# A change to a kernel

A Trainium2 kernel in raw Bass. Each change is traced through the code before it is run; then its result is given, and at the end why.

## The inputs

From the reference program:

~~~python
kernel_name = 'mk_decoder_preln_d1_seqx_r4_3db0e2'
~~~

The reference program's inputs, by name, type and shape:

~~~text
x: float32 [8, 512, 512]
ctx_2048: float32 [8, 64, 512]
itok_BxS_0_1023: int32 [8, 512]
L0_attn_wq: float32 [512, 512]
L0_attn_wk: float32 [512, 256]
L0_attn_wv: float32 [512, 256]
L0_attn_wo: float32 [512, 512]
L0_xattn_W_kvc: float32 [512, 128]
L0_xattn_W_dq: float32 [512, 192]
L0_xattn_W_uq: float32 [192, 2048]
L0_xattn_W_qr: float32 [192, 1024]
L0_xattn_W_uk: float32 [128, 2048]
L0_xattn_W_kr: float32 [128, 64]
L0_xattn_W_uv: float32 [128, 2048]
L0_xattn_W_o: float32 [2048, 512]
L0_ffn_w_gate: float32 [2048, 512]
L0_ffn_w_up: float32 [2048, 512]
L0_ffn_w_down: float32 [512, 2048]
~~~

## The kernel

This version passes the check below. Parts that the changes do not touch are left out, as marked.

~~~python
from contextlib import ExitStack
import concourse.bass as bass
from concourse import mybir
P = 128
F32 = mybir.dt.float32
F32R = mybir.dt.float32r
BF16 = mybir.dt.bfloat16
F8 = mybir.dt.float8e4
I32 = mybir.dt.int32
ALU = mybir.AluOpType
ACT = mybir.ActivationFunctionType
AX = mybir.AxisListType
B, S, D = 8, 512, 512
NT = S // P
KC = D // P
H, G, HD = 16, 8, 32
LK, KVC, QC, R = 64, 128, 192, 64
QC1 = QC - P
HP = H // 2
F = 2048
FC = F // P
FG = F // 512
EPS = 1e-5
NEG = -1e30
MAGIC = 12582912.0
SELF_SCALE = float(HD) ** -0.5
X_SCALE = float(P + R) ** -0.5
C512 = float(D) ** -0.5
C2048 = float(F) ** -0.5
NCOPY = 6
PER = dict(
    x_in=16, seg_in=16, stack=3 * NCOPY * 16, rows_in=64, v_in=16, ak_in=48, store0=32, store1=32,
# ... lines 33 to 43 left out
def block_kernel(nc, x, seg, ctxT, wq, wk, wv, wo, wkvc, wdq, wuqT, wqr, wukT, wkr2, wkrs2, wuvT, wox,
                 gateT, upT, downT, had, rope, krope, iota, ident, out):
    ctx = ExitStack()
    with ctx:
        base = 16512
        at_byte = [base]
        def place(name, shape, dt, offset=None):
            size = 1
            for n in shape[1:]:
                size *= n
            size *= {F32: 4, F32R: 4, I32: 4, BF16: 2, F8: 1}[dt]
            if offset is None:
                offset = at_byte[0]
                at_byte[0] += (size + 31) // 32 * 32
            return nc.alloc_sbuf_tensor_at(name, shape, dt, offset=offset)
        wq_sb = place("wq_sb", [P, KC, D], F32)
        wk_sb = place("wk_sb", [P, KC, G * HD], F32)
        wv_sb = place("wv_sb", [P, KC, G * HD], F32)
        wo_sb = place("wo_sb", [P, KC, D], F32)
        wdq_sb = place("wdq_sb", [P, KC, QC], F32)
        wqr0 = place("wqr0", [P, H * R], F32)
        wqr1 = place("wqr1", [QC1, H * R], F32)
        had_sb = place("had_sb", [P, KC, D], F32R)
        ffn_at = at_byte[0]
        gate_w = place("gate_w", [P, KC, F], F8)
        up_w = place("up_w", [P, KC, F], F8)
        down_w = place("down_w", [P, FC, D], F8)
        rope_sb = place("rope_sb", [P, 4, S], F32)
        ident_f = place("ident_f", [P, P], F32)
        ident_b = place("ident_b", [P, P], BF16)
        iota_sb = place("iota_sb", [P, LK], F32)
# ... lines 75 to 77 left out
        xcur_at = at_byte[0]
        xcur = place("xcur", [P, NT, D], F32)
        had_in = place("had_in", [P, KC, D], F32, xcur_at)
        xin_at = at_byte[0]
        xin = place("xin", [P, NT, D], F32)
# ... lines 83 to 98 left out
        wsum = place("wsum", [P, 3], F32)
        wsc = place("wsc", [P, 3], F32)
        wthr = place("wthr", [P, 6], F32)
        ones = place("ones", [P, P], F32, ones_at)
        arena = at_byte[0]
        A_ROPE, A_Q = arena, arena + 16384
        A_K = A_Q + 32768
        A_V = A_K + 16384
        A_P = A_V + 4 * (G * P + 32) * 4
        A_XT = A_P + 16384
        A_XN = A_XT + 8192
        A_RC = A_XN + 4096
# ... lines 111 to 145 left out
        wox_sb = place("wox_sb", [P, H, D], F32, arena)
        nn = place("nn", [P, H, D], F32, arena + 32768)
        wukT_sb = place("wukT_sb", [P, H, KVC], F32, arena + 65536)
        wuqT_sb = place("wuqT_sb", [P, H, QC], F32, arena + 73728)
        wuvT_sb = place("wuvT_sb", [P, H, KVC], F32, arena + 86016)
        mt = place("mt", [P, H, QC], F32, arena + 94208)
        kd_all = place("kd_all", [P, B, 2, P], F32, arena + 106496)
        ast0 = place("ast0", [P, B, H, LK], F32, arena)
        ast1 = place("ast1", [QC1, B, H, LK], F32, arena + 32768)
        vst = place("vst", [P, 4, D], F32, ffn_at)
        ktmp = place("ktmp", [P, 4, D], F32, ffn_at + 8192)
        ctxT_sb = place("ctxT_sb", [P, KC, D], F32, xcur_at)
        wkvc_sb = place("wkvc_sb", [P, KC, KVC], F32, xin_at)
        kvT = place("kvT", [P, B * LK], F32, xin_at + 2048)
        wkr_sb = place("wkr_sb", [P, 2, P], F32, xin_at + 4096)
        krope_sb = place("krope_sb", [P, 4, LK], F32, xin_at + 5120)
        wst = [place(f"wst{n}", [P, KC * F], F32, arena + 32768 * n) for n in range(3)]
        wlow = place("wlow", [P, KC * F], BF16, arena + 98304)
        ps = ctx.enter_context(nc.psum_tensor("ps", [P, 8, 512], F32))
        v_dram = nc.dram_tensor("v_scratch", [B, H, LK, D], F32, kind="Internal").ap()
        a0_dram = nc.dram_tensor("a0_scratch", [B, P, H * LK], F32, kind="Internal").ap()
        a1_dram = nc.dram_tensor("a1_scratch", [B, QC1, H * LK], F32, kind="Internal").ap()
        k_dram = nc.dram_tensor("k_scratch", [B, P, 2 * P], F32, kind="Internal").ap()
        sems = {n: ctx.enter_context(nc.semaphore(n)) for n in PER}
        def psem(name):
            return ctx.enter_context(nc.semaphore(name))
        in_weights, in_kv, in_ffn, in_const = psem("in_weights"), psem("in_kv"), psem("in_ffn"), psem("in_const")
        p_ps, p_act, p_dve, p_ffn_ps = psem("p_ps"), psem("p_act"), psem("p_dve"), psem("p_ffn_ps")
        p_vstore = [psem(f"p_vstore{n}") for n in range(4)]
        p_store = psem("p_store")
        ffn_step, p_const, kv_done = psem("ffn_step"), psem("p_const"), psem("kv_done")
        p_kzero, ffn_done, vw_const, vw_zero = psem("p_kzero"), psem("ffn_done"), psem("vw_const"), psem("vw_zero")
        passed, in_had, had_ready = psem("passed"), psem("in_had"), psem("had_ready")
        def at(name, i, k):
            return i * PER[name] + (PER[name] + k)
        def apart(eng):
            eng.sem_inc(passed, 1)
        block = ctx.enter_context(nc.Block())
        @block.sync
        def _(sp):
            for name in PER:
                sp.sem_inc(sems[name], PER[name])
            for dst, src in (
                (ctxT_sb[:, :, :], ctxT.rearrange("(c p) n -> p c n", p=P)),
                (wkvc_sb[:, :, :], wkvc.rearrange("(c p) n -> p c n", p=P)),
                (wkr_sb[:, 0, :], wkr2), (wkr_sb[:, 1, :], wkrs2),
                (krope_sb[:, :, :], krope), (ident_f[:, :], ident),
                (wukT_sb[:, :, :], wukT.rearrange("(h p) n -> p h n", p=P)),
                (wuqT_sb[:, :, :], wuqT.rearrange("(h p) n -> p h n", p=P)),
                (wuvT_sb[:, :, :], wuvT.rearrange("(h p) n -> p h n", p=P)),
                (wox_sb[:, :, :], wox.rearrange("(h p) n -> p h n", p=P)),
            ):
                sp.dma_start(dst, src).then_inc(in_kv, 16)
            for dst, src in (
                (wq_sb[:, :, :], wq.rearrange("(c p) n -> p c n", p=P)),
                (wk_sb[:, :, :], wk.rearrange("(c p) n -> p c n", p=P)),
                (wv_sb[:, :, :], wv.rearrange("(c p) n -> p c n", p=P)),
                (wo_sb[:, :, :], wo.rearrange("(c p) n -> p c n", p=P)),
                (wdq_sb[:, :, :], wdq.rearrange("(c p) n -> p c n", p=P)),
                (wqr0[:, :], wqr[0:P, :]), (wqr1[:, :], wqr[P:QC, :]),
                (rope_sb[:, :, :], rope), (iota_sb[:, :], iota),
            ):
                sp.dma_start(dst, src).then_inc(in_weights, 16)
            for n in range(4 * H):
                bp, h = n // H, n % H
                sp.wait_ge(p_dve if n % 2 else p_act, PV_DVE[n] if n % 2 else PV_ACT[n])
                sp.dma_start(v_dram[2 * bp:2 * bp + 2, h, :, :],
                             vst[:, n % 4, :]).then_inc(p_vstore[n % 4], 16)
            sp.wait_ge(kv_done, 2)
            sp.dma_start(a0_dram.rearrange("b p n -> p b n"),
                         ast0[:, :, :, :].rearrange("p b h k -> p b (h k)")).then_inc(p_store, 16)
            sp.dma_start(a1_dram.rearrange("b p n -> p b n"),
                         ast1[:, :, :, :].rearrange("p b h k -> p b (h k)")).then_inc(p_store, 16)
            sp.dma_start(k_dram.rearrange("b p n -> p b n"),
                         kd_all[:, :, :, :].rearrange("p b t n -> p b (t n)")).then_inc(p_store, 16)
            for n in range(4):
                sp.wait_ge(p_vstore[n], 16 * H)
            sp.wait_ge(p_store, 48)
            for n, w in enumerate((gateT.rearrange("(c p) n -> p c n", p=P), upT.rearrange("(c p) n -> p c n", p=P),
                                   downT.rearrange("(c p) n -> p c n", p=P))):
                sp.dma_start(wst[n][:, :].rearrange("p (c n) -> p c n", n=w.shape[2]), w).then_inc(in_ffn, 16)
            sp.dma_start(had_in[:, :, :], had.rearrange("(c p) n -> p c n", p=P)).then_inc(in_had, 16)
            sp.dma_start(xin[:, :, :], x[0, :, :].rearrange("(t p) d -> p t d", p=P)).then_inc(sems["x_in"], 16)
            def stack(i, j, ahead=0):
                dst = ks[:, :, :] if j == 0 else qs[:, G * (j - 1):G * j, :]
                kinds = (0, 0, 1) if j == 0 else (0, 1, 0)
                for kind in range(2):
                    name = "rope_l" if kind else "rope_h"
                    sp.wait_ge(sems[name], at(name, i, ahead * 6 + 2 * j + 2))
                    for c in range(3):
                        if kinds[c] != kind:
                            continue
                        for odd in range(2):
                            r0 = 32 * c + 16 * odd
                            sp.dma_start(dst[r0:r0 + 16, :, :].bitcast(F32),
                                         parts[:, 2 * kind + odd, :].bitcast(F32)).then_inc(sems["stack"], 16)
            stack(0, 0)
            stack(0, 1)
            def batch_row(i, more):
                def row(t):
                    return t[bass.ds(i, 1)]
# ... lines 247 to 261 left out
                sp.wait_ge(sems["st_ps"], at("st_ps", i, PER["st_ps"]))
                sp.dma_start(ak0[:, :], row(a0_dram).rearrange("o p n -> (o p) n")).then_inc(sems["ak_in"], 16)
                sp.dma_start(ak1[:, :], row(a1_dram).rearrange("o p n -> (o p) n")).then_inc(sems["ak_in"], 16)
                sp.dma_start(kd[:, :, :].rearrange("p t n -> p (t n)"),
                             row(k_dram).rearrange("o p n -> (o p) n")).then_inc(sems["ak_in"], 16)
                sp.wait_ge(sems["x1"], at("x1", i, PER["x1"]))
                sp.dma_start(xin[:, :, :], x[bass.ds(i + 1 if more else i, 1)].rearrange("o (t p) d -> p (o t) d", p=P)
                             ).then_inc(sems["x_in"], 16)
                for t in range(NT):
                    if t == NT - 1:
# ... lines 272 to 285 left out
        @block.tensor
        def _(pe):
            def prologue_bank(n):
                if n >= 8:
                    s, k = PJOBS[n - 8]
                    pe.wait_ge(p_act if s == "act" else p_dve, k)
                return n % 8
            pe.wait_ge(in_kv, 160)
            n = 0
            b_ = prologue_bank(n)
            for c in range(KC):
                mm = pe.matmul(ps[:, b_, :], wkvc_sb[:, c, :], ctxT_sb[:, c, :], start=c == 0, stop=c == KC - 1)
            mm.then_inc(p_ps, 1)
            n += 1
            pe.wait_ge(p_act, 1)
            for s in range(2):
                pe.matmul(ps[:, prologue_bank(n), :], wkr_sb[:, s, :], kvT[:, :], start=True, stop=True).then_inc(p_ps, 1)
                n += 1
            for h in range(H):
                pe.matmul(ps[:, prologue_bank(n), 0:QC], wukT_sb[:, h, :], wuqT_sb[:, h, :], start=True, stop=True
                          ).then_inc(p_ps, 1)
                n += 1
            for h in range(H):
                pe.matmul(ps[:, prologue_bank(n), :], wuvT_sb[:, h, :], wox_sb[:, h, :], start=True, stop=True
                          ).then_inc(p_ps, 1)
                n += 1
            pe.wait_ge(p_dve, NN_DVE)
            for m in range(4 * H):
                bp, h = m // H, m % H
                pe.matmul(ps[:, prologue_bank(n), :], kvT[:, bp * P:(bp + 1) * P], nn[:, h, :], start=True, stop=True
                          ).then_inc(p_ps, 1)
                n += 1
            for h in range(H):
                pe.matmul(ps[:, prologue_bank(n), :], mt[:, h, 0:P], kvT[:, :], start=True, stop=True).then_inc(p_ps, 1)
                n += 1
                pe.matmul(ps[0:QC1, prologue_bank(n), :], mt[:, h, P:QC], kvT[:, :], start=True, stop=True).then_inc(p_ps, 1)
                n += 1
            pe.wait_ge(ffn_step, 3)
            pe.wait_ge(p_const, 2)
            pe.matmul(ps[:, prologue_bank(n), 0:3], ones[:, :], wsum[:, :], start=True, stop=True).then_inc(p_ffn_ps, 1)
            pe.wait_ge(in_weights, 144)
            pe.wait_ge(ffn_done, 1)
            pe.wait_ge(vw_const, 1)
            pe.wait_ge(had_ready, 1)
            i = 0
            reader = {}
            def take(*banks):
                need = {}
                for b in banks:
                    if b in reader:
                        name, k = reader[b]
                        need[name] = max(need.get(name, k), k)
                for name, k in need.items():
                    pe.wait_ge(sems[name], at(name, i, k))
            def transposes_of_xn(n, b, ahead=0):
                pe.wait_ge(sems["xn"], at("xn", i, 12 * ahead + n + 1))
                take(b)
                for c in range(KC):
                    mm = pe.transpose(ps[:, b, c * P:(c + 1) * P], xn[:, n % 2, c * P:(c + 1) * P], ident_f[:, :])
                mm.then_inc(sems["xt_ps"], 1)
                reader[b] = ("xt", 12 * ahead + n + 1) if n < 8 else ("xt_lo", n - 7)
            def project(j, ahead=0):
                if j == 0:
                    pe.wait_ge(sems["xt"], at("xt", i, 12 * ahead + 4))
                for odd in range(2):
                    b = 2 + 2 * j + odd
                    take(b)
                    for c in range(KC):
                        w = wk_sb[:, c, odd * P:(odd + 1) * P] if j == 0 else \
                            wq_sb[:, c, (2 * j - 2 + odd) * P:(2 * j - 1 + odd) * P]
                        mm = pe.matmul(ps[:, b, :], w, xT[:, c, :], start=c == 0, stop=c == KC - 1)
                    mm.then_inc(sems["proj"], 1)
                    reader[b] = ("rope_m", 12 * ahead + 4 * j + 4)
            for t in range(NT):
                transposes_of_xn(t, t % 2)
            project(0)
            project(1)
            with pe.Fori(0, B) as i:
                reader.clear()
                reader.update({0: ("y", 0), 1: ("y", 0), 2: ("rope_m", 4), 3: ("rope_m", 4),
                               4: ("rope_m", 8), 5: ("rope_m", 8), 6: ("f2int", 0), 7: ("f2int", 0)})
# ... lines 367 to 630 left out
        def _(act):
            for n, (s, k) in enumerate(PJOBS):
                if s != "act":
                    continue
                act.wait_ge(p_ps, n + 1)
                if n == 0:
                    act.copy(kvT[:, :], ps[:, 0, :]).then_inc(p_act, 1)
                elif 3 <= n < 3 + H:
                    act.copy(mt[:, n - 3, :], ps[:, n % 8, 0:QC]).then_inc(p_act, 1)
                elif V0 <= n < A0:
                    m = n - V0
                    if m >= 4:
                        act.wait_ge(p_vstore[m % 4], 16 * (m // 4))
                    act.copy(vst[:, m % 4, :], ps[:, n % 8, :]).then_inc(p_act, 1)
                else:
                    h = (n - A0) // 2
                    act.copy(ast1[:, :, h, :], ps[0:QC1, n % 8, :].rearrange("p (b k) -> p b k", b=B)).then_inc(p_act, 1)
            act.wait_ge(p_act, NACT)
            act.sem_inc(kv_done, 1)
            act.wait_ge(in_kv, 160)
            act.copy(ident_b[:, :], ident_f[:, :]).then_inc(p_const, 1)
            act.wait_ge(in_had, 16)
            act.copy(had_sb[:, :, :], had_in[:, :, :]).then_inc(had_ready, 1)
            i = 0
            def evacuate_xt(n, b, out, ahead=0):
                act.wait_ge(sems["xt_ps"], at("xt_ps", i, 12 * ahead + n + 1))
                act.copy(out, ps[:, b, :].rearrange("p (c q) -> p c q", c=KC)).then_inc(sems["xt"], 1)
            def high_parts(j, ahead=0):
                if j < 2:
                    act.wait_ge(sems["rope_cv"], at("rope_cv", i, 4 * ahead + 2 * j + 2))
                else:
                    act.wait_ge(sems["rope_c"], at("rope_c", i, 2))
                if j:
                    act.wait_ge(sems["stack"], at("stack", i, 16 * NCOPY * (3 * ahead + j)))
                for odd in range(2):
                    act.copy(parts[:, odd, :], rot[:, 2 * odd, :]).then_inc(sems["rope_h"], 1)
            for t in range(NT):
                evacuate_xt(t, t % 2, xT[:, :, t * P:(t + 1) * P])
            high_parts(0)
            high_parts(1)
            with act.Fori(0, B) as i:
# ... lines 672 to 675 left out
                def maxima(hg):
                    act.wait_ge(sems["nmt_ps"], at("nmt_ps", i, hg + 1))
                    if hg:
                        act.wait_ge(sems["rows_in"], at("rows_in", i, 32))
                    act.copy(rows[:, :], ps[0:H, 0, :]).then_inc(sems["nmt"], 1)
                def exponentials(j):
                    act.wait_ge(sems["st_ps"], at("st_ps", i, j + 1))
# ... lines 683 to 699 left out
                for m, q in enumerate((qc0, qc1)):
                    act.wait_ge(sems["dq_ps"], at("dq_ps", i, m + 1))
                    act.copy(q[:, :], ps[0:q.shape[0], 6 + m, :]).then_inc(sems["qc"], 1)
                def cross_exp(t):
                    act.wait_ge(sems["centred"], at("centred", i, t + 1))
# ... lines 705 to 801 left out
                high_parts(1, 1)
        @block.vector
        def _(dve):
            dve.wait_ge(in_kv, 160)
            for n, (s, k) in enumerate(PJOBS):
                if s != "dve":
                    continue
                dve.wait_ge(p_ps, n + 1)
                if n in (1, 2):
                    b3 = ps[:, n, :].rearrange("p (b k) -> p b k", b=B)
                    for v in range(2):
                        tab = krope_sb[:, 2 * v + n - 1:2 * v + n, :].broadcast_to([P, B, LK])
                        last = dve.tensor_tensor(ktmp[:, 2 * v + n - 1, :].rearrange("p (b k) -> p b k", b=B), b3, tab,
                                                 ALU.mult)
                    last.then_inc(p_dve, 1)
                    if n == 2:
                        dve.wait_ge(p_dve, 2)
                        dve.wait_ge(p_kzero, 1)
                        for v in range(2):
                            for u in range(2):
                                q = slice(64 * u, 64 * u + 64)
                                last = dve.tensor_tensor(
                                    kd_all[q, :, v, q],
                                    ktmp[q, 2 * v, :].rearrange("p (b k) -> p b k", b=B),
                                    ktmp[q, 2 * v + 1, :].rearrange("p (b k) -> p b k", b=B), ALU.add)
                elif 3 + H <= n < V0:
                    dve.tensor_copy(nn[:, n - 3 - H, :], ps[:, n % 8, :]).then_inc(p_dve, 1)
                elif V0 <= n < A0:
                    m = n - V0
                    if m >= 4:
                        dve.wait_ge(p_vstore[m % 4], 16 * (m // 4))
                    dve.tensor_copy(vst[:, m % 4, :], ps[:, n % 8, :]).then_inc(p_dve, 1)
                else:
                    h = (n - A0) // 2
                    if h == 0:
                        dve.wait_ge(p_ps, A0)
                    dve.tensor_copy(ast0[:, :, h, :], ps[:, n % 8, :].rearrange("p (b k) -> p b k", b=B)).then_inc(p_dve, 1)
            dve.wait_ge(p_dve, NDVE)
            dve.sem_inc(kv_done, 1)
            dve.wait_ge(in_ffn, 48)
            for n in range(3):
                dve.tensor_reduce(wsum[:, n:n + 1], wst[n][:, :], AX.X, ALU.add, apply_absolute_value=True
                                  ).then_inc(ffn_step, 1)
            dve.wait_ge(p_ffn_ps, 1)
            dve.tensor_scalar(wsc[:, :], ps[:, NJOBS % 8, 0:3], 1.0 / (F * D), EPS, ALU.mult, ALU.max).then_inc(ffn_step, 1)
            dve.wait_ge(ffn_step, 4)
            dve.tensor_scalar(wthr[:, 0:3], wsc[:, :], 0.5, None, ALU.mult).then_inc(ffn_step, 1)
            dve.tensor_scalar(wthr[:, 3:6], wsc[:, :], -0.5, None, ALU.mult).then_inc(ffn_step, 1)
            for n, w in enumerate((gate_w, up_w, down_w)):
                dve.wait_ge(ffn_step, 6 + 2 * n)
                dve.tensor_scalar(wlow[:, :], wst[n][:, :], wthr[:, 3 + n:4 + n], None, ALU.is_lt).then_inc(ffn_step, 1)
                dve.wait_ge(ffn_step, 7 + 2 * n)
                dve.scalar_tensor_tensor(w[:, :, :].rearrange("p c n -> p (c n)"), wst[n][:, :], wthr[:, n:n + 1],
                                         wlow[:, :], ALU.is_gt, ALU.subtract, saturate=False).then_inc(ffn_step, 1)
            dve.wait_ge(ffn_step, 12)
            dve.sem_inc(ffn_done, 1)
            dve.wait_ge(in_weights, 144)
            i = 0
            steps = [0]
            def step(ins):
                steps[0] += 1
                ins.then_inc(sems["dve_step"], 1)
            def settle():
                dve.wait_ge(sems["dve_step"], at("dve_step", i, steps[0]))
            def ln_stats(n, src):
                step(dve.bn_stats(stats[:, n, :], src))
                settle()
                apart(dve)
                dve.bn_aggr(mv[:, n, :], stats[:, n, :]).then_inc(sems["mv"], 1)
            def ln_normalise(n, src, ahead=0):
                dve.wait_ge(sems["rstd"], at("rstd", i, 12 * ahead + n + 1))
                dve.wait_ge(sems["xt_ps"], at("xt_ps", i, 12 * ahead + n - 1))
                dve.tensor_scalar(xn[:, n % 2, :], src, mv[:, n, 0:1], rstd[:, n:n + 1], ALU.subtract, ALU.mult
                                  ).then_inc(sems["xn"], 1)
            def rotate(j, ahead=0):
                dve.wait_ge(sems["proj"], at("proj", i, 6 * ahead + 2 * j + 2))
                if j:
                    dve.wait_ge(sems["rope_l"], at("rope_l", i, 6 * ahead + 2 * j))
                for v in range(4):
                    dve.tensor_tensor(rot[:, v, :], ps[:, 2 + 2 * j + v % 2, :], rope_sb[:, (v + v // 2) % 2, :],
                                      ALU.mult).then_inc(sems["rope_m"], 1)
            def low_parts(j, ahead=0):
                for odd in range(2):
# ... lines 885 to 887 left out
            def combine(j, ahead=0):
                dve.wait_ge(sems["rope_m"], at("rope_m", i, 12 * ahead + 4 * j + 4))
                dve.tensor_tensor(rot[:, 0, :], rot[:, 0, :], rot[:, 1, :], ALU.subtract).then_inc(sems["rope_cv"], 1)
                dve.tensor_tensor(rot[:, 2, :], rot[:, 2, :], rot[:, 3, :], ALU.add).then_inc(sems["rope_cv"], 1)
            def first_stats(ahead=0):
                dve.wait_ge(sems["x_in"], at("x_in", i, 16 * ahead + 16))
                for t in range(NT):
                    ln_stats(t, xin[:, t, :])
            first_stats()
            for t in range(NT):
                ln_normalise(t, xin[:, t, :])
            for j in range(2):
                rotate(j)
                combine(j)
                low_parts(j)
            steps_before = steps[0]
            with dve.Fori(0, B) as i:
# ... lines 905 to 951 left out
                for t in range(NT):
                    dve.wait_ge(sems["wo_ps"], at("wo_ps", i, t + 1))
                    if t < 2:
                        dve.wait_ge(sems[f"store{t}"], at(f"store{t}", i, 0))
                    dve.tensor_tensor(xcur[:, t, :], ps[:, t, :], xin[:, t, :], ALU.add).then_inc(sems["x1"], 1)
                    dve.wait_ge(sems["x1"], at("x1", i, t + 1))
                    ln_stats(4 + t, xcur[:, t, :])
# ... lines 959 to 972 left out
                def mask_and_centre(t):
# ... lines 974 to 980 left out
                    dve.tensor_tensor(e, ps[:, b0:b0 + 2, :].rearrange("p b (h k) -> p (b h) k", k=LK),
                                      maskt[:, t:t + 1, :].broadcast_to([P, H, LK]), ALU.add).then_inc(sems["masked"], 1)
                    dve.wait_ge(sems["masked"], at("masked", i, t + 1))
                    step(dve.tensor_reduce(xmax[:, t, :], e, AX.X, ALU.max))
# ... lines 985 to 992 left out
                def residual2(t):
                    dve.wait_ge(sems["xo_ps"], at("xo_ps", i, t + 1))
                    dve.tensor_tensor(xcur[:, t, :], ps[:, 2 + t % 2, :], xcur[:, t, :], ALU.add).then_inc(sems["x2"], 1)
                def ffn_stats(t):
                    dve.wait_ge(sems["x2"], at("x2", i, t + 1))
                    ln_stats(8 + t, xcur[:, t, :])
                def ffn_ln(t):
                    ln_normalise(8 + t, xcur[:, t, :])
# ... lines 1001 to 1015 left out
                def ffn_scales(t):
                    dve.wait_ge(sems["had_ps"], at("had_ps", i, t + 1))
                    scales(fs, t, ps[:, ROT_BANK[t], :], C512, (0, 1)).then_inc(sems["fsc"], 1)
# ... lines 1019 to 1063 left out
                def ffn_scales2(t):
# ... lines 1065 to 1070 left out
                    settle()
                    scales(f2s, t, None, C2048, (2,)).then_inc(sems["f2sc"], 1)
                def ffn_int2(t):
                    for half in range(2):
# ... lines 1075 to 1081 left out
                def ffn_out(t):
                    dve.wait_ge(sems["down_ps"], at("down_ps", i, t + 1))
                    dve.scalar_tensor_tensor(xcur[:, t, :], ps[:, DOWN_BANK[t], :], f2s[:, t, 5:6], xcur[:, t, :],
                                             ALU.mult, ALU.add).then_inc(sems["y"], 1)
                rotate_queries(0)
                mask_and_centre(0)
# ... lines 1088 to 1154 left out
        def _(pool):
            pool.memset(mhalf[:, :], -0.5).then_inc(sems["pool_step"], 1)
            pool.memset(ones[:, :], 1.0).then_inc(p_const, 1)
            pool.memset(kd_all[:, :, :, :], 0.0).then_inc(p_kzero, 1)
            pool.wait_ge(ffn_done, 1)
            pool.memset(vw[:, :, :], 0.0).then_inc(vw_zero, 1)
            pool.wait_ge(vw_zero, 1)
            pool.memset(vw[:, :, 0:G * P].rearrange("p t (g c) -> p t g c", c=P)[:, :, :, 96:128], 1.0).then_inc(vw_const, 1)
            i = 0
            steps = [1]
            def step(ins):
                steps[0] += 1
                ins.then_inc(sems["pool_step"], 1)
            def settle():
                pool.wait_ge(sems["pool_step"], at("pool_step", i, steps[0]))
                apart(pool)
# ... lines 1171 to 1179 left out
            with pool.Fori(0, B) as i:
# ... lines 1181 to 1183 left out
                pool.tensor_tensor(rot[:, 0, :], rot[:, 0, :], rot[:, 1, :], ALU.subtract).then_inc(sems["rope_c"], 1)
                pool.tensor_tensor(rot[:, 2, :], rot[:, 2, :], rot[:, 3, :], ALU.add).then_inc(sems["rope_c"], 1)
                pool.wait_ge(sems["hidT_ps"], at("hidT_ps", i, 0))
                pool.wait_ge(sems["rope_c"], at("rope_c", i, 2))
# ... lines 1188 to 1198 left out
                for t in range(NT):
# ... lines 1200 to 1203 left out
                    if t < NT - 1:
                        step(last)
                        settle()
                last.then_inc(sems["maskt"], 1)
                for t in range(NT):
                    rsqrt(4 + t)
# ... lines 1210 to 1239 left out
MAX_AT = {j: (20 + j,) for j in range(12)}
MAX_JOBS = [(8 * (n // 16) + 2 * (n % 4), (n % 16) // 4, 2 * (n % 3) if n < 16 else 2 + 2 * (n % 2) if n < 20 else 0) for n in range(32)]
XT_BANK = [4, 6, 2, 0]
ROT_BANK = [5, 7, 3, 1]
INT_BANK = [4, 0, 0, 0]
GU_BANK = [[0, 2, 4, 6], [4, 6, 0, 2], [2, 4, 6, 0], [0, 2, 4, 6]]
HT_BANK = [4, 2, 2, 2]
DOWN_BANK = [2, 0, 0, 0]
V0 = 3 + 2 * H
A0 = V0 + 4 * H
NJOBS = A0 + 2 * H
def _jobs():
    jobs, count = [], {"act": 0, "dve": 0}
    for n in range(NJOBS):
        if n == 0 or 3 <= n < 3 + H:
            s = "act"
        elif n in (1, 2) or 3 + H <= n < V0:
            s = "dve"
        elif n < A0:
            s = "dve" if (n - V0) % 2 else "act"
        else:
            s = "act" if (n - A0) % 2 else "dve"
        count[s] += 1
        jobs.append((s, count[s]))
    return jobs, count
PJOBS, _COUNT = _jobs()
NACT, NDVE = _COUNT["act"], _COUNT["dve"]
NN_DVE = PJOBS[V0 - 1][1]
PV_ACT = {m: PJOBS[V0 + m][1] for m in range(4 * H)}
PV_DVE = PV_ACT
def _tables(np):
    f = np.float32
    had = np.array([[1.0]], f)
    while had.shape[0] < D:
        had = np.block([[had, had], [had, -had]]).astype(f)
    inv = (f(1.0) / np.power(f(10000.0), np.arange(0, HD, 2, dtype=f) / f(HD))).astype(f)
    ang = (np.arange(S, dtype=f)[:, None] * inv[None, :]).T.astype(f)
    selfrope = np.stack([np.cos(ang), np.sin(ang)]).repeat(8, axis=1)
    inv2 = (f(1.0) / np.power(f(10000.0), np.arange(R // 2, dtype=f) / f(R // 2))).astype(f)
    ang2 = (np.arange(S, dtype=f)[:, None] * inv2[None, :]).T.astype(f)
    xrope = np.tile(np.stack([np.cos(ang2), np.sin(ang2)]), (1, 4, 1))
    rope = np.concatenate([selfrope, xrope]).transpose(1, 0, 2).astype(f)
    c, s = np.cos(ang2[:, :LK]), np.sin(ang2[:, :LK])
    krope = np.stack([np.concatenate([c, c]), np.concatenate([-s, s]), np.concatenate([s, s]),
                      np.concatenate([c, -c])])
    krope = np.tile(krope, (1, 2, 1)).transpose(1, 0, 2).astype(f)
    iota = np.tile(np.arange(LK, dtype=f), (P, 1))
    return dict(had=had, rope=rope, krope=krope, iota=iota, ident=np.eye(P, dtype=f))
def kernel(x, ctx_2048, itok_BxS_0_1023, L0_attn_wq, L0_attn_wk, L0_attn_wv, L0_attn_wo, L0_xattn_W_kvc,
# ... lines 1289 to 1299 left out
        ctxT=a(ctx_2048).reshape(B * LK, D).T,
        wq=a(L0_attn_wq).reshape(D, 2, 8, HD // 2, 2).transpose(0, 1, 4, 3, 2).reshape(D, D),
        wk=a(L0_attn_wk).reshape(D, G, HD // 2, 2).transpose(0, 3, 2, 1).reshape(D, G * HD),
        wv=a(L0_attn_wv), wo=a(L0_attn_wo), wkvc=a(L0_xattn_W_kvc), wdq=a(L0_xattn_W_dq),
        wuqT=a(L0_xattn_W_uq).T, wqr=a(L0_xattn_W_qr), wukT=a(L0_xattn_W_uk).T,
        wkr2=np.concatenate([wkr, wkr], axis=1), wkrs2=np.concatenate([swapped, swapped], axis=1),
        wuvT=a(L0_xattn_W_uv).T, wox=a(L0_xattn_W_o),
        gateT=a(L0_ffn_w_gate).T, upT=a(L0_ffn_w_up).T, downT=a(L0_ffn_w_down).T,
# ... lines 1308 to 1311 left out
    for name, v in data.items():
        v = np.ascontiguousarray(v)
        arrays[f"in_{name}"] = v
        args[name] = nc.dram_tensor(f"in_{name}", v.shape, mybir.dt.from_np(v.dtype), kind="ExternalInput").ap()
    out = nc.dram_tensor("out_0", (B, S, D), F32, kind="ExternalOutput").ap()
# ... lines 1317 to 1320 left out
~~~

## The check

Each version is built for the chip and then run in the instruction-level simulator with its race detector on. The run must end, and the outputs must be finite and agree with the reference within bounds. A version can fail by a data race, a semaphore race, a deadlock, NaN or inf, wrong values, a read of memory that it has not written, or a refusal by the build. The simulator fills memory that was never written with NaN and refuses most reads of bytes that still belong to an earlier tile.

## Change 1, to the kernel above

~~~diff
--- before.py
+++ after.py
@@ -64,10 +64,10 @@
         wqr0 = place("wqr0", [P, H * R], F32)
         wqr1 = place("wqr1", [QC1, H * R], F32)
         had_sb = place("had_sb", [P, KC, D], F32R)
-        ffn_at = at_byte[0]
         gate_w = place("gate_w", [P, KC, F], F8)
         up_w = place("up_w", [P, KC, F], F8)
         down_w = place("down_w", [P, FC, D], F8)
+        rope_at = at_byte[0]
         rope_sb = place("rope_sb", [P, 4, S], F32)
         ident_f = place("ident_f", [P, P], F32)
         ident_b = place("ident_b", [P, P], BF16)
@@ -148,19 +148,19 @@
         wukT_sb = place("wukT_sb", [P, H, KVC], F32, arena + 65536)
         wuqT_sb = place("wuqT_sb", [P, H, QC], F32, arena + 73728)
         wuvT_sb = place("wuvT_sb", [P, H, KVC], F32, arena + 86016)
-        mt = place("mt", [P, H, QC], F32, arena + 94208)
-        kd_all = place("kd_all", [P, B, 2, P], F32, arena + 106496)
-        ast0 = place("ast0", [P, B, H, LK], F32, arena)
+        mt = place("mt", [P, H, QC], F32, arena + 98304)
+        kd_all = place("kd_all", [P, B, 2, P], F32, rope_at)
+        ast0 = place("ast0", [P, B, H, LK], F32, arena + 65536)
         ast1 = place("ast1", [QC1, B, H, LK], F32, arena + 32768)
-        vst = place("vst", [P, 4, D], F32, ffn_at)
-        ktmp = place("ktmp", [P, 4, D], F32, ffn_at + 8192)
+        vst = place("vst", [P, 4, D], F32, xcur_at)
+        ktmp = place("ktmp", [P, 4, D], F32, arena + 32768)
         ctxT_sb = place("ctxT_sb", [P, KC, D], F32, xcur_at)
         wkvc_sb = place("wkvc_sb", [P, KC, KVC], F32, xin_at)
-        kvT = place("kvT", [P, B * LK], F32, xin_at + 2048)
+        kvT = place("kvT", [P, B * LK], F32, base + 40960)
         wkr_sb = place("wkr_sb", [P, 2, P], F32, xin_at + 4096)
         krope_sb = place("krope_sb", [P, 4, LK], F32, xin_at + 5120)
-        wst = [place(f"wst{n}", [P, KC * F], F32, arena + 32768 * n) for n in range(3)]
-        wlow = place("wlow", [P, KC * F], BF16, arena + 98304)
+        wst = [place(f"wst{n}", [P, KC * F], F32, arena if n == 1 else base) for n in range(3)]
+        wlow = place("wlow", [P, KC * F], F8, base + 32768)
         ps = ctx.enter_context(nc.psum_tensor("ps", [P, 8, 512], F32))
         v_dram = nc.dram_tensor("v_scratch", [B, H, LK, D], F32, kind="Internal").ap()
         a0_dram = nc.dram_tensor("a0_scratch", [B, P, H * LK], F32, kind="Internal").ap()
@@ -169,11 +169,13 @@
         sems = {n: ctx.enter_context(nc.semaphore(n)) for n in PER}
         def psem(name):
             return ctx.enter_context(nc.semaphore(name))
-        in_weights, in_kv, in_ffn, in_const = psem("in_weights"), psem("in_kv"), psem("in_ffn"), psem("in_const")
+        in_ctx, in_mt, in_nn, in_qkv, in_weights = (psem(n) for n in ("in_ctx", "in_mt", "in_nn", "in_qkv", "in_weights"))
+        in_ffn = [psem(f"in_ffn{n}") for n in range(3)]
         p_ps, p_act, p_dve, p_ffn_ps = psem("p_ps"), psem("p_act"), psem("p_dve"), psem("p_ffn_ps")
         p_vstore = [psem(f"p_vstore{n}") for n in range(4)]
         p_store = psem("p_store")
-        ffn_step, p_const, kv_done = psem("ffn_step"), psem("p_const"), psem("kv_done")
+        ffn_step, p_const, kd_made = psem("ffn_step"), psem("p_const"), psem("kd_made")
+        arena_free = psem("arena_free")
         p_kzero, ffn_done, vw_const, vw_zero = psem("p_kzero"), psem("ffn_done"), psem("vw_const"), psem("vw_zero")
         passed, in_had, had_ready = psem("passed"), psem("in_had"), psem("had_ready")
         def at(name, i, k):
@@ -183,49 +185,58 @@
         block = ctx.enter_context(nc.Block())
         @block.sync
         def _(sp):
+            def load(sem, *pairs):
+                for dst, src in pairs:
+                    sp.dma_start(dst, src).then_inc(sem, 16)
+            def load_ffn(n):
+                w = (gateT, upT, downT)[n].rearrange("(c p) n -> p c n", p=P)
+                load(in_ffn[n], (wst[n][:, :].rearrange("p (c n) -> p c n", n=w.shape[2]), w))
+            load(in_ctx, (ctxT_sb[:, :, :], ctxT.rearrange("(c p) n -> p c n", p=P)),
+                 (wkvc_sb[:, :, :], wkvc.rearrange("(c p) n -> p c n", p=P)),
+                 (wkr_sb[:, 0, :], wkr2), (wkr_sb[:, 1, :], wkrs2), (krope_sb[:, :, :], krope), (ident_f[:, :], ident))
+            load(in_mt, (wukT_sb[:, :, :], wukT.rearrange("(h p) n -> p h n", p=P)),
+                 (wuqT_sb[:, :, :], wuqT.rearrange("(h p) n -> p h n", p=P)))
+            load(in_nn, (wuvT_sb[:, :, :], wuvT.rearrange("(h p) n -> p h n", p=P)),
+                 (wox_sb[:, :, :], wox.rearrange("(h p) n -> p h n", p=P)))
+            load_ffn(0)
             for name in PER:
                 sp.sem_inc(sems[name], PER[name])
-            for dst, src in (
-                (ctxT_sb[:, :, :], ctxT.rearrange("(c p) n -> p c n", p=P)),
-                (wkvc_sb[:, :, :], wkvc.rearrange("(c p) n -> p c n", p=P)),
-                (wkr_sb[:, 0, :], wkr2), (wkr_sb[:, 1, :], wkrs2),
-                (krope_sb[:, :, :], krope), (ident_f[:, :], ident),
-                (wukT_sb[:, :, :], wukT.rearrange("(h p) n -> p h n", p=P)),
-                (wuqT_sb[:, :, :], wuqT.rearrange("(h p) n -> p h n", p=P)),
-                (wuvT_sb[:, :, :], wuvT.rearrange("(h p) n -> p h n", p=P)),
-                (wox_sb[:, :, :], wox.rearrange("(h p) n -> p h n", p=P)),
-            ):
-                sp.dma_start(dst, src).then_inc(in_kv, 16)
-            for dst, src in (
-                (wq_sb[:, :, :], wq.rearrange("(c p) n -> p c n", p=P)),
-                (wk_sb[:, :, :], wk.rearrange("(c p) n -> p c n", p=P)),
-                (wv_sb[:, :, :], wv.rearrange("(c p) n -> p c n", p=P)),
-                (wo_sb[:, :, :], wo.rearrange("(c p) n -> p c n", p=P)),
-                (wdq_sb[:, :, :], wdq.rearrange("(c p) n -> p c n", p=P)),
-                (wqr0[:, :], wqr[0:P, :]), (wqr1[:, :], wqr[P:QC, :]),
-                (rope_sb[:, :, :], rope), (iota_sb[:, :], iota),
-            ):
-                sp.dma_start(dst, src).then_inc(in_weights, 16)
+            sp.wait_ge(p_dve, 2)
+            load(sems["x_in"], (xin[:, :, :], x[0, :, :].rearrange("(t p) d -> p t d", p=P)))
+            sp.wait_ge(kd_made, 4)
+            load(p_store, (k_dram.rearrange("b p n -> p b n"), kd_all[:, :, :, :].rearrange("p b t n -> p b (t n)")))
+            sp.wait_ge(p_ps, V0)
+            load_ffn(1)
             for n in range(4 * H):
                 bp, h = n // H, n % H
-                sp.wait_ge(p_dve if n % 2 else p_act, PV_DVE[n] if n % 2 else PV_ACT[n])
+                sp.wait_ge(p_act, PV_ACT[n])
                 sp.dma_start(v_dram[2 * bp:2 * bp + 2, h, :, :],
                              vst[:, n % 4, :]).then_inc(p_vstore[n % 4], 16)
-            sp.wait_ge(kv_done, 2)
-            sp.dma_start(a0_dram.rearrange("b p n -> p b n"),
-                         ast0[:, :, :, :].rearrange("p b h k -> p b (h k)")).then_inc(p_store, 16)
-            sp.dma_start(a1_dram.rearrange("b p n -> p b n"),
-                         ast1[:, :, :, :].rearrange("p b h k -> p b (h k)")).then_inc(p_store, 16)
-            sp.dma_start(k_dram.rearrange("b p n -> p b n"),
-                         kd_all[:, :, :, :].rearrange("p b t n -> p b (t n)")).then_inc(p_store, 16)
+                if n == 40:
+                    sp.wait_ge(ffn_step, 6)
+                    load_ffn(2)
+            for g in range(4):
+                sp.wait_ge(p_act, A_ACT[g])
+                hk = slice(4 * LK * g, 4 * LK * (g + 1))
+                load(p_store,
+                     (a0_dram.rearrange("b p n -> p b n")[:, :, hk],
+                      ast0[:, :, :, :].rearrange("p b h k -> p b (h k)")[:, :, hk]),
+                     (a1_dram.rearrange("b p n -> p b n")[:, :, hk],
+                      ast1[:, :, :, :].rearrange("p b h k -> p b (h k)")[:, :, hk]))
+                if g == 2:
+                    sp.wait_ge(ffn_done, 1)
+                    load(in_qkv, (wk_sb[:, :, :], wk.rearrange("(c p) n -> p c n", p=P)),
+                         (wq_sb[:, :, :], wq.rearrange("(c p) n -> p c n", p=P)),
+                         (wv_sb[:, :, :], wv.rearrange("(c p) n -> p c n", p=P)), (iota_sb[:, :], iota))
             for n in range(4):
                 sp.wait_ge(p_vstore[n], 16 * H)
-            sp.wait_ge(p_store, 48)
-            for n, w in enumerate((gateT.rearrange("(c p) n -> p c n", p=P), upT.rearrange("(c p) n -> p c n", p=P),
-                                   downT.rearrange("(c p) n -> p c n", p=P))):
-                sp.dma_start(wst[n][:, :].rearrange("p (c n) -> p c n", n=w.shape[2]), w).then_inc(in_ffn, 16)
-            sp.dma_start(had_in[:, :, :], had.rearrange("(c p) n -> p c n", p=P)).then_inc(in_had, 16)
-            sp.dma_start(xin[:, :, :], x[0, :, :].rearrange("(t p) d -> p t d", p=P)).then_inc(sems["x_in"], 16)
+            load(in_had, (had_in[:, :, :], had.rearrange("(c p) n -> p c n", p=P)))
+            sp.wait_ge(p_store, 144)
+            sp.sem_inc(arena_free, 1)
+            load(in_qkv, (rope_sb[:, :, :], rope))
+            load(in_weights, (wo_sb[:, :, :], wo.rearrange("(c p) n -> p c n", p=P)),
+                 (wdq_sb[:, :, :], wdq.rearrange("(c p) n -> p c n", p=P)),
+                 (wqr0[:, :], wqr[0:P, :]), (wqr1[:, :], wqr[P:QC, :]))
             def stack(i, j, ahead=0):
                 dst = ks[:, :, :] if j == 0 else qs[:, G * (j - 1):G * j, :]
                 kinds = (0, 0, 1) if j == 0 else (0, 1, 0)
@@ -286,11 +297,14 @@
         @block.tensor
         def _(pe):
             def prologue_bank(n):
-                if n >= 8:
-                    s, k = PJOBS[n - 8]
+                if n >= PBANKS:
+                    s, k = PJOBS[n - PBANKS]
                     pe.wait_ge(p_act if s == "act" else p_dve, k)
-                return n % 8
-            pe.wait_ge(in_kv, 160)
+                return n % PBANKS
+            def sum_ffn_weights(m):
+                pe.wait_ge(ffn_step, 6 * m + 1)
+                pe.matmul(ps[:, PBANKS, m:m + 1], ones[:, :], wsum[:, m:m + 1], start=True, stop=True).then_inc(p_ffn_ps, 1)
+            pe.wait_ge(in_ctx, 96)
             n = 0
             b_ = prologue_bank(n)
             for c in range(KC):
@@ -301,32 +315,35 @@
             for s in range(2):
                 pe.matmul(ps[:, prologue_bank(n), :], wkr_sb[:, s, :], kvT[:, :], start=True, stop=True).then_inc(p_ps, 1)
                 n += 1
+            pe.wait_ge(in_mt, 32)
             for h in range(H):
                 pe.matmul(ps[:, prologue_bank(n), 0:QC], wukT_sb[:, h, :], wuqT_sb[:, h, :], start=True, stop=True
                           ).then_inc(p_ps, 1)
                 n += 1
+            pe.wait_ge(in_nn, 32)
             for h in range(H):
                 pe.matmul(ps[:, prologue_bank(n), :], wuvT_sb[:, h, :], wox_sb[:, h, :], start=True, stop=True
                           ).then_inc(p_ps, 1)
                 n += 1
-            pe.wait_ge(p_dve, NN_DVE)
+            pe.wait_ge(p_act, NN_ACT)
+            pe.wait_ge(p_const, 1)
             for m in range(4 * H):
                 bp, h = m // H, m % H
+                if m in (18, 48):
+                    sum_ffn_weights(m // 24)
                 pe.matmul(ps[:, prologue_bank(n), :], kvT[:, bp * P:(bp + 1) * P], nn[:, h, :], start=True, stop=True
                           ).then_inc(p_ps, 1)
                 n += 1
             for h in range(H):
+                if h == 6:
+                    sum_ffn_weights(2)
                 pe.matmul(ps[:, prologue_bank(n), :], mt[:, h, 0:P], kvT[:, :], start=True, stop=True).then_inc(p_ps, 1)
                 n += 1
                 pe.matmul(ps[0:QC1, prologue_bank(n), :], mt[:, h, P:QC], kvT[:, :], start=True, stop=True).then_inc(p_ps, 1)
                 n += 1
-            pe.wait_ge(ffn_step, 3)
-            pe.wait_ge(p_const, 2)
-            pe.matmul(ps[:, prologue_bank(n), 0:3], ones[:, :], wsum[:, :], start=True, stop=True).then_inc(p_ffn_ps, 1)
-            pe.wait_ge(in_weights, 144)
+            pe.wait_ge(p_act, NACT)
+            pe.wait_ge(in_qkv, 80)
             pe.wait_ge(ffn_done, 1)
-            pe.wait_ge(vw_const, 1)
-            pe.wait_ge(had_ready, 1)
             i = 0
             reader = {}
             def take(*banks):
@@ -360,6 +377,9 @@
                 transposes_of_xn(t, t % 2)
             project(0)
             project(1)
+            pe.wait_ge(vw_const, 1)
+            pe.wait_ge(had_ready, 1)
+            pe.wait_ge(in_weights, 64)
             with pe.Fori(0, B) as i:
                 reader.clear()
                 reader.update({0: ("y", 0), 1: ("y", 0), 2: ("rope_m", 4), 3: ("rope_m", 4),
@@ -633,22 +653,27 @@
                 if s != "act":
                     continue
                 act.wait_ge(p_ps, n + 1)
+                if n == 3 + H:
+                    act.wait_ge(kd_made, 4)
                 if n == 0:
                     act.copy(kvT[:, :], ps[:, 0, :]).then_inc(p_act, 1)
                 elif 3 <= n < 3 + H:
-                    act.copy(mt[:, n - 3, :], ps[:, n % 8, 0:QC]).then_inc(p_act, 1)
-                elif V0 <= n < A0:
+                    act.copy(mt[:, n - 3, :], ps[:, n % PBANKS, 0:QC]).then_inc(p_act, 1)
+                elif n < V0:
+                    act.copy(nn[:, n - 3 - H, :], ps[:, n % PBANKS, :]).then_inc(p_act, 1)
+                elif n < A0:
                     m = n - V0
                     if m >= 4:
                         act.wait_ge(p_vstore[m % 4], 16 * (m // 4))
-                    act.copy(vst[:, m % 4, :], ps[:, n % 8, :]).then_inc(p_act, 1)
+                    act.copy(vst[:, m % 4, :], ps[:, n % PBANKS, :]).then_inc(p_act, 1)
                 else:
                     h = (n - A0) // 2
-                    act.copy(ast1[:, :, h, :], ps[0:QC1, n % 8, :].rearrange("p (b k) -> p b k", b=B)).then_inc(p_act, 1)
-            act.wait_ge(p_act, NACT)
-            act.sem_inc(kv_done, 1)
-            act.wait_ge(in_kv, 160)
+                    rows_, a = (QC1, ast1) if (n - A0) % 2 else (P, ast0)
+                    act.copy(a[:, :, h, :], ps[0:rows_, n % PBANKS, :].rearrange("p (b k) -> p b k", b=B)
+                             ).then_inc(p_act, 1)
+            act.wait_ge(in_ctx, 96)
             act.copy(ident_b[:, :], ident_f[:, :]).then_inc(p_const, 1)
+            act.wait_ge(ffn_done, 1)
             act.wait_ge(in_had, 16)
             act.copy(had_sb[:, :, :], had_in[:, :, :]).then_inc(had_ready, 1)
             i = 0
@@ -802,60 +827,41 @@
                 high_parts(1, 1)
         @block.vector
         def _(dve):
-            dve.wait_ge(in_kv, 160)
-            for n, (s, k) in enumerate(PJOBS):
-                if s != "dve":
-                    continue
+            dve.wait_ge(in_ctx, 96)
+            for n in (1, 2):
                 dve.wait_ge(p_ps, n + 1)
-                if n in (1, 2):
-                    b3 = ps[:, n, :].rearrange("p (b k) -> p b k", b=B)
-                    for v in range(2):
-                        tab = krope_sb[:, 2 * v + n - 1:2 * v + n, :].broadcast_to([P, B, LK])
-                        last = dve.tensor_tensor(ktmp[:, 2 * v + n - 1, :].rearrange("p (b k) -> p b k", b=B), b3, tab,
-                                                 ALU.mult)
-                    last.then_inc(p_dve, 1)
-                    if n == 2:
-                        dve.wait_ge(p_dve, 2)
-                        dve.wait_ge(p_kzero, 1)
-                        for v in range(2):
-                            for u in range(2):
-                                q = slice(64 * u, 64 * u + 64)
-                                last = dve.tensor_tensor(
-                                    kd_all[q, :, v, q],
-                                    ktmp[q, 2 * v, :].rearrange("p (b k) -> p b k", b=B),
-                                    ktmp[q, 2 * v + 1, :].rearrange("p (b k) -> p b k", b=B), ALU.add)
-                elif 3 + H <= n < V0:
-                    dve.tensor_copy(nn[:, n - 3 - H, :], ps[:, n % 8, :]).then_inc(p_dve, 1)
-                elif V0 <= n < A0:
-                    m = n - V0
-                    if m >= 4:
-                        dve.wait_ge(p_vstore[m % 4], 16 * (m // 4))
-                    dve.tensor_copy(vst[:, m % 4, :], ps[:, n % 8, :]).then_inc(p_dve, 1)
-                else:
-                    h = (n - A0) // 2
-                    if h == 0:
-                        dve.wait_ge(p_ps, A0)
-                    dve.tensor_copy(ast0[:, :, h, :], ps[:, n % 8, :].rearrange("p (b k) -> p b k", b=B)).then_inc(p_dve, 1)
-            dve.wait_ge(p_dve, NDVE)
-            dve.sem_inc(kv_done, 1)
-            dve.wait_ge(in_ffn, 48)
-            for n in range(3):
+                b3 = ps[:, n, :].rearrange("p (b k) -> p b k", b=B)
+                for v in range(2):
+                    tab = krope_sb[:, 2 * v + n - 1:2 * v + n, :].broadcast_to([P, B, LK])
+                    last = dve.tensor_tensor(ktmp[:, 2 * v + n - 1, :].rearrange("p (b k) -> p b k", b=B), b3, tab,
+                                             ALU.mult)
+                last.then_inc(p_dve, 1)
+            dve.wait_ge(p_dve, 2)
+            dve.wait_ge(p_kzero, 1)
+            for v in range(2):
+                for u in range(2):
+                    q = slice(64 * u, 64 * u + 64)
+                    dve.tensor_tensor(kd_all[q, :, v, q], ktmp[q, 2 * v, :].rearrange("p (b k) -> p b k", b=B),
+                                      ktmp[q, 2 * v + 1, :].rearrange("p (b k) -> p b k", b=B), ALU.add
+                                      ).then_inc(kd_made, 1)
+            for n, w in enumerate((gate_w, up_w, down_w)):
+                dve.wait_ge(in_ffn[n], 16)
                 dve.tensor_reduce(wsum[:, n:n + 1], wst[n][:, :], AX.X, ALU.add, apply_absolute_value=True
                                   ).then_inc(ffn_step, 1)
-            dve.wait_ge(p_ffn_ps, 1)
-            dve.tensor_scalar(wsc[:, :], ps[:, NJOBS % 8, 0:3], 1.0 / (F * D), EPS, ALU.mult, ALU.max).then_inc(ffn_step, 1)
-            dve.wait_ge(ffn_step, 4)
-            dve.tensor_scalar(wthr[:, 0:3], wsc[:, :], 0.5, None, ALU.mult).then_inc(ffn_step, 1)
-            dve.tensor_scalar(wthr[:, 3:6], wsc[:, :], -0.5, None, ALU.mult).then_inc(ffn_step, 1)
-            for n, w in enumerate((gate_w, up_w, down_w)):
-                dve.wait_ge(ffn_step, 6 + 2 * n)
-                dve.tensor_scalar(wlow[:, :], wst[n][:, :], wthr[:, 3 + n:4 + n], None, ALU.is_lt).then_inc(ffn_step, 1)
-                dve.wait_ge(ffn_step, 7 + 2 * n)
+                dve.wait_ge(p_ffn_ps, n + 1)
+                dve.tensor_scalar(wsc[:, n:n + 1], ps[:, PBANKS, n:n + 1], 1.0 / (F * D), EPS, ALU.mult, ALU.max
+                                  ).then_inc(ffn_step, 1)
+                dve.wait_ge(ffn_step, 6 * n + 2)
+                dve.tensor_scalar(wthr[:, n:n + 1], wsc[:, n:n + 1], 0.5, None, ALU.mult).then_inc(ffn_step, 1)
+                dve.tensor_scalar(wthr[:, 3 + n:4 + n], wsc[:, n:n + 1], -0.5, None, ALU.mult).then_inc(ffn_step, 1)
+                dve.wait_ge(ffn_step, 6 * n + 4)
+                dve.tensor_scalar(wlow[:, :], wst[n][:, :], wthr[:, 3 + n:4 + n], None, ALU.is_lt, saturate=False
+                                  ).then_inc(ffn_step, 1)
+                dve.wait_ge(ffn_step, 6 * n + 5)
                 dve.scalar_tensor_tensor(w[:, :, :].rearrange("p c n -> p (c n)"), wst[n][:, :], wthr[:, n:n + 1],
                                          wlow[:, :], ALU.is_gt, ALU.subtract, saturate=False).then_inc(ffn_step, 1)
-            dve.wait_ge(ffn_step, 12)
+            dve.wait_ge(ffn_step, 18)
             dve.sem_inc(ffn_done, 1)
-            dve.wait_ge(in_weights, 144)
             i = 0
             steps = [0]
             def step(ins):
@@ -894,8 +900,10 @@
                 for t in range(NT):
                     ln_stats(t, xin[:, t, :])
             first_stats()
+            dve.wait_ge(p_ps, NJOBS)
             for t in range(NT):
                 ln_normalise(t, xin[:, t, :])
+            dve.wait_ge(in_qkv, 80)
             for j in range(2):
                 rotate(j)
                 combine(j)
@@ -1156,7 +1164,7 @@
             pool.memset(mhalf[:, :], -0.5).then_inc(sems["pool_step"], 1)
             pool.memset(ones[:, :], 1.0).then_inc(p_const, 1)
             pool.memset(kd_all[:, :, :, :], 0.0).then_inc(p_kzero, 1)
-            pool.wait_ge(ffn_done, 1)
+            pool.wait_ge(arena_free, 1)
             pool.memset(vw[:, :, :], 0.0).then_inc(vw_zero, 1)
             pool.wait_ge(vw_zero, 1)
             pool.memset(vw[:, :, 0:G * P].rearrange("p t (g c) -> p t g c", c=P)[:, :, :, 96:128], 1.0).then_inc(vw_const, 1)
@@ -1248,25 +1256,12 @@
 V0 = 3 + 2 * H
 A0 = V0 + 4 * H
 NJOBS = A0 + 2 * H
-def _jobs():
-    jobs, count = [], {"act": 0, "dve": 0}
-    for n in range(NJOBS):
-        if n == 0 or 3 <= n < 3 + H:
-            s = "act"
-        elif n in (1, 2) or 3 + H <= n < V0:
-            s = "dve"
-        elif n < A0:
-            s = "dve" if (n - V0) % 2 else "act"
-        else:
-            s = "act" if (n - A0) % 2 else "dve"
-        count[s] += 1
-        jobs.append((s, count[s]))
-    return jobs, count
-PJOBS, _COUNT = _jobs()
-NACT, NDVE = _COUNT["act"], _COUNT["dve"]
-NN_DVE = PJOBS[V0 - 1][1]
-PV_ACT = {m: PJOBS[V0 + m][1] for m in range(4 * H)}
-PV_DVE = PV_ACT
+PBANKS = 7
+PJOBS = [("dve", n) if n in (1, 2) else ("act", n + 1 if n < 1 else n - 1) for n in range(NJOBS)]
+NACT = PJOBS[NJOBS - 1][1]
+NN_ACT = PJOBS[V0 - 1][1]
+PV_ACT = [PJOBS[V0 + m][1] for m in range(4 * H)]
+A_ACT = [PJOBS[A0 + 8 * g + 7][1] for g in range(4)]
 def _tables(np):
     f = np.float32
     had = np.array([[1.0]], f)
~~~

### Trace

1. The diff, hunk by hunk.
- Placement: `rope_at` is new. `mt`, `kd_all`, `ast0`, `vst`, `ktmp`, `kvT`, `wst` and `wlow` move, and `wlow` becomes F8.
- Semaphores: `in_kv` splits into `in_ctx`, `in_mt`, `in_nn`; `in_qkv`, `in_ffn[3]`, `kd_made`, `arena_free` are new; `kv_done` goes.
- SP: loads are reordered, stores split into four groups, weights loaded late.
- PE: 7 prologue banks, with bank 7 for three one-column sums.
- ACT: all evacuations except jobs 1 and 2.
- DVE: rope keys, then ternary weights one matrix at a time; the `in_weights` wait is replaced.
- Pool: `vw` waits on `arena_free`.
- Tables: `PJOBS` and its constants.

2. Fixed map, as offsets from `base`: wq 0–8192, wk –12288, wv –16384, wo –24576, wdq –27648, wqr0 –31744, wqr1 –35840, had_sb –44032, gate –52224, up –60416, down –68608, rope –76800. `wst0` and `wst2` take 0–32768, `wlow` 32768–40960 (4*2048 bytes), `kvT` 40960–43008. These are disjoint from each other and from the fp8 results. `kd_all` is 8*2*128*4 = 8192 bytes and exactly fills rope_sb.

3. Arena map: wox or `wst1` 0–32768; nn, ktmp or ast1 32768–65536; wukT, wuqT, wuvT 65536–94208, under ast0 65536–98304; mt 98304–110592. In the body, rope space starts at 0, Q at 16384, K at 49152, V at 65536, XT at 98816, XN at 107008, RC at 111104.

4. Does `ktmp` collide with nn? ACT has `if n == 3 + H: act.wait_ge(kd_made, 4)`. The four adds each increment once, so 4 means all have read ktmp. That closes it.

5. Are load counts right? in_ctx has six loads, 96. in_mt and in_nn have two each, 32. in_qkv has wk, wq, wv, iota and rope, 80. in_weights has wo, wdq, wqr0, wqr1, 64. p_store has one k store plus 4*2, giving 144. Each shared DMA semaphore is waited on only at its full total, which fits the Trainium skill's DMA page: an intermediate count does not say which bytes landed.

6. Job numbering: job 0 is act 1, jobs 1 and 2 are dve 1 and 2, job 3 is act 2. Job 7 reuses bank 0 after act 1, jobs 8 and 9 wait for dve 1 and 2, job 10 for act 2. The last, 130, reuses bank 4 after job 123, act 122. ACT reads `n % PBANKS`, and DVE reads banks 1 and 2 as `n`. The banks agree.

7. Can x overwrite xin space too soon? It covers wkvc, wkr and krope. SP waits `p_dve` 2; DVE reached that after `p_ps` 3, so PE has read wkvc and wkr, and krope's products are finished on the FIFO engine. kvT no longer lies there. Safe.

8. Weight loads. Gate starts at once into an untouched region. Up waits `p_ps, V0`, after the last wox read. Down waits `ffn_step, 6`. For n=0 the steps are reduce 1, wsc 2, wthr 3 and 4, wlow 5, ternary 6; hence wst0's last read is finished. For n=2 they run 13 to 18. `sum_ffn_weights(m)` waits 1, 7, 13, each after that column of wsum is written. Bank 7 column 1 is written only after step 7, past the DVE read at step 2. No bank conflict.

9. Can these waits form a cycle? PE at m=18 needs step 1, which needs only gate. SP at n=40 has already issued store 40 and waits for step 6, supplied by the sum at m=18. PE at m=48 needs step 7, from the up load issued before the V loop. At h=6 PE needs step 13: the down load follows n=40, and DVE finishes matrix 1 with p_ffn_ps 2. SP groups 0 and 1 need heads 3 and 7, group 2 then needs ffn_done. Nothing in the path to step 18 waits for that SP point, so progress continues.

10. V ring: ACT at m=44 waits p_vstore[0] for 176, eleven stores, the last being store 40, already issued. At the end each slot has 16 stores, 256. had_in then overwrites vst after all four waits. vst overlays ctxT, read by job 0 long before V0. Closed.

11. A stores: `A_ACT[g]` is job A0+8g+7, head 4g+3's second half; the slice 256g to 256g+256 holds heads 4g to 4g+3. Both ast buffers are complete for it. ast1 overlays nn only after all V matmuls, and ast0 overlays weights already consumed.

12. Overwrites by late weights: wk, wq, wv follow ffn_done, so wst2 is dead. wo, wdq, wqr0, wqr1 follow both ffn_done and p_store 144, covering wlow too. Rope follows the k store. had_sb covers part of wlow and kvT; ACT has waited ffn_done and, through its last job, p_ps NJOBS. All closed.

13. Is `p_const` 1 ambiguous, as Pool's ones and ACT's ident_b both increment it? ACT's copy comes after the A jobs, whose matmuls PE issues after the wait; only Pool can satisfy it. ident_b's former second count is replaced by `had_ready`, on a later copy of the same ACT queue, which the skill calls strict FIFO. PE waits it before `Fori`, and the printed prologue transposes use ident_f. This ends safely.

14. Body writes into prologue memory: xn overlaps mt, but DVE waits `p_ps, NJOBS`; xT overlaps mt and follows PE's transposes. rot overlies wst1 after ffn_done. qs, ks stacks follow p_store 144 on SP. vw overlaps ast0 and Pool waits arena_free, incremented after the same wait. rotate reads rope after `in_qkv, 80`. Banks are free by `p_act, NACT` and ffn_done.

15. What do early LN statistics touch? Their addresses and `ones_at` are in left-out lines; DVE issues them after step 18, so all ones reads are over. Pool's iota reader and possible hidden in_weights waits are left out too; printed PE and DVE waits are consistently changed.

16. Legality: fp8 wlow holds only 0 or 1, VectorE converts to fp32 internally, and `saturate=False` matches the existing fp8 write. One-column wsum is fp32 into bank 7. Threshold columns n and 3+n match the old order. The values are unchanged.

17. No fault follows from the printed lines. The riskiest access is the down load over gate's staging space, closed by `sp.wait_ge(ffn_step, 6)`; next is kvT under had_sb, closed by ACT's final p_ps wait. A pass is forecast, with hidden waits as the remaining doubt.

Verdict before the run: it passes the check (chance of passing: 80 in 100).

### Result

The version deadlocked.

~~~text
DeadlockException: Deadlock detected!
simulate(): machine quiescent with 53 timeline(s) still parked — deadlock:
  core 0 I-2710: parked on SemWait { wait: SyncWait { sync_type: semaphore, id: 185, ant_name: Some("p_ps"), wait_mode: sem_ge_imm, wait_value: Some(84), wait_reg: None }, receive_overhead_ns: 4 }
  core 0 I-3365: parked on SemWait { wait: SyncWait { sync_type: semaphore, id: 188, ant_name: Some("p_ffn_ps"), wait_mode: sem_ge_imm, wait_value: Some(2), wait_reg: None }, receive_overhead_ns: 7 }
  core 0 I-340: parked on SemWait { wait: SyncWait { sync_type: semaphore, id: 186, ant_name: Some("p_act"), wait_mode: sem_ge_imm, wait_value: Some(82), wait_reg: None }, receive_overhead_ns: 0 }
  core 0 I-4432: parked on SemWait { wait: SyncWait { sync_type: semaphore, id: 197, ant_name: Some("arena_free"), wait_mode: sem_ge_imm, wait_value: Some(1), wait_reg: None }, receive_overhead_ns: 35 }
[cut]
~~~

## Trying a fix

The message, which is cut, shows three parked waits. `p_ps` 84 is ACT's wait for job 83, V job m=48, since V0 is 35. `p_act` 82 is SP's wait for `PV_ACT[48]`. `p_ffn_ps` 2 is DVE's wait for the second column sum. All three lack what PE issues from m=48 on. There the changed line `sum_ffn_weights(m // 24)` passes 48 // 24 = 2, not 1, so PE waits for `ffn_step` 13. DVE has reached 7 and cannot go on to 12, let alone 13, without that second sum. A repair must map 18 to 0 and 48 to 1. Changing the divisor to 48 does this and leaves both call positions alone. The other printed call, at h=6, rightly passes 2.

~~~diff
--- before.py
+++ after.py
@@ -331,5 +331,5 @@
                 bp, h = m // H, m % H
                 if m in (18, 48):
-                    sum_ffn_weights(m // 24)
+                    sum_ffn_weights(m // 48)
                 pe.matmul(ps[:, prologue_bank(n), :], kvT[:, bp * P:(bp + 1) * P], nn[:, h, :], start=True, stop=True
                           ).then_inc(p_ps, 1)
~~~

With divisor 48, PE at m=48 waits for step 7, supplied by the up load issued before the V stores. Its sum raises `p_ffn_ps` to 2, DVE reaches 12, and the down load, already released at step 6, supplies 13 for h=6. Counts and space stay the same. The remaining risk lies after the prologue: hidden `in_weights` waits, or early writes of tiles at left-out addresses, which the deadlock would have hidden. Chance of passing: 86 in 100.

The patched version passed the check.

The run confirms that the wrong index caused the deadlock; on a chip the patched version was not run. The patch cures the fault, adds no order and gives up nothing of the change. Passing 1 at `m == 48` directly would do as well. "Shows three parked waits" is false: the message prints four, the last being Pool's `pool.wait_ge(arena_free, 1)`, which waits behind SP. The hidden waits feared in the forecast caused no failure.

## Why change 1 failed

Each wait must have an increment that can be reached without passing the wait itself; the rule follows from the code. Before the change PE waited once for `ffn_step` 3, which the three reductions supply without any sum, and one matmul summed all columns. A chip would likely hang too (not run); the Trainium skill's page on debugging hangs lists unsatisfiable semaphore waits as a cause.

The trace in hindsight. Step 9 failed: "PE at m=48 needs step 7" assumes that the argument is 1. The printed `sum_ffn_weights(m // 24)` was never evaluated. Evaluating it and setting the result beside DVE's `dve.wait_ge(p_ffn_ps, n + 1)` would have shown the cycle before the run.

Its conclusions that DVE finishes matrix 1 and that "progress continues" fall with it.

Step 8 rests on the same assumption: "waits 1, 7, 13" holds for the arguments 0, 1 and 2, but the printed calls pass 0, 2 and 2 and so ask for 1, 13 and 13. The call at `h == 6` is never reached. Its remark that bank 7 column 1 is written is false as well, since no call of the failing version writes it. Step 16's claim that the values are unchanged lacks a basis for that version, because matrix 1 never gets its scale.

Step 17's finding of no fault rests on these. The store counts of step 10, the job numbering of step 6 and the address map hold on recount. Step 5's sentence that each shared DMA semaphore is waited on only at its full total is too wide: ACT waits on `p_vstore` at intermediate multiples, such as the 176 of step 10, which is safe because each slot has only one store in flight.

To carry over. When a loop derives an index from its trip numbers, evaluate the expression for every trip that uses it and put the result into the semaphore threshold before checking the wait graph for a cycle.
